# A change to a kernel

A Trainium2 kernel in raw Bass. Each change is traced through the code before it is run; then its result is given, and at the end why.

## The inputs

From the reference program:

~~~python
kernel_name = 'mk_seq_preln_d2_jaxref_r8_ba61b9'
~~~

The reference program's inputs, by name, type and shape:

~~~text
L0_attn_x: float32 [4, 1024, 128]
L0_attn_wq: float32 [128, 128]
L0_attn_bq: float32 [128]
L0_attn_wk: float32 [128, 128]
L0_attn_bk: float32 [128]
L0_attn_wv: float32 [128, 128]
L0_attn_bv: float32 [128]
L0_attn_wo: float32 [128, 128]
L0_attn_bo: float32 [128]
L0_ffn_Wqkv: float32 [6, 128, 3072]
L0_ffn_q_scale: float32 [6, 64]
L0_ffn_k_scale: float32 [6, 64]
L0_ffn_Wo: float32 [6, 1024, 128]
L0_ffn_ln_g: float32 [6, 128]
L0_ffn_ln_b: float32 [6, 128]
L0_ffn_W1: float32 [6, 128, 682]
L0_ffn_b1: float32 [6, 682]
L0_ffn_W2: float32 [6, 341, 128]
L0_ffn_b2: float32 [6, 128]
L1_attn_W_Q: float32 [128, 128]
L1_attn_W_K: float32 [128, 128]
L1_attn_W_V: float32 [128, 128]
L1_attn_W_O: float32 [128, 128]
L1_ffn_g1: float32 [128]
L1_ffn_g2: float32 [128]
L1_ffn_Wq: float32 [128, 128]
L1_ffn_Wkc: float32 [32, 128]
L1_ffn_Wvc: float32 [32, 128]
L1_ffn_Wo: float32 [128, 128]
L1_ffn_Wr: float32 [8, 128]
L1_ffn_expert_bias: float32 [8]
L1_ffn_sW1: float32 [128, 128]
L1_ffn_sW2: float32 [128, 128]
L1_ffn_sW3: float32 [128, 128]
L1_ffn_eW1: float32 [8, 128, 128]
L1_ffn_eW2: float32 [8, 128, 128]
L1_ffn_eW3: float32 [8, 128, 128]
~~~

## The kernel

This version passes the check below. Parts that the changes do not touch are left out, as marked.

~~~python
from collections import defaultdict
from contextlib import ExitStack
from itertools import cycle
import numpy as np
import concourse.bass as bass
from concourse import mybir
F32 = mybir.dt.float32
F32R = mybir.dt.float32r
BF16 = mybir.dt.bfloat16
U32 = mybir.dt.uint32
I32 = mybir.dt.int32
ACT = mybir.ActivationFunctionType
ALU = mybir.AluOpType
AX = mybir.AxisListType
P = 128
D = 128
BATCH, SEQ = 4, 1024
TILES = SEQ // P
NT = BATCH * TILES
BANK = 512
CHUNKS = SEQ // BANK
TPB = BANK // P
HEADS_PER_UNIT = 4
ROWS = P // HEADS_PER_UNIT
EPS_LN, EPS_RMS = 1e-5, 1e-6
PAUSE1, PAUSE2, CLOSED, ENDING, PREPARE = 2, 4, 3, 16, 24
MASKED = -1.0e30
DEPTH, LHEADS, LDIM, WINDOW = 6, 16, 64, 32
# ... lines 29 to 34 stand in the diff
ROUNDS, LAGS = 12, (0, 14, 23, 29)
FED_EVERY, OPENING_EVERY, PREPARING_EVERY = (3, 0), (4, 2), (6, 4)
FBLOCKS = [(k, min(P, FF - k)) for k in range(0, FF, P)]
DHEADS, DDIM = 4, 32
EXPERTS = 8
# ... lines 40 to 43 left out
    def wait_ge(self, semaphore, value):
        if value > self.passed.get(semaphore.name, 0):
            self.passed[semaphore.name] = value
            self.engine.wait_ge(semaphore, value)
class Tally:
    def __init__(self, semaphore):
        self.semaphore, self.count = semaphore, 0
    def step(self):
        self.count += 1
        return self.semaphore, 1
    def now(self):
        return self.semaphore, self.count
# ... lines 56 to 62 left out
        self.banks = [psum[:, n, :] for n in range(8)]
        self.filled = [self.semaphore(f"bank{n}_filled") for n in range(8)]
        self.emptied = [self.semaphore(f"bank{n}_emptied") for n in range(8)]
        self.fills = [0] * 8
        self.chain = Tally(self.semaphore("vector_chain"))
# ... lines 68 to 74 left out
        self.mean_var = self.sb(scope, "mean_var", [2, TILES, 2])
        self.spread = self.sb(scope, "spread", [2, TILES, 2])
# ... lines 77 to 84 left out
    def sb(self, scope, name, shape, dt=F32):
        return scope.enter_context(self.nc.sbuf_tensor(name, [P] + list(shape), dt))
    def place(self, order, rings):
        number, slot, counts = {}, {}, {}
        for step in order:
# ... lines 90 to 105 left out
        loaded, ones_set, turned = (self.semaphore(n) for n in ("dma_constants", "ones_set", "constants_cast"))
# ... lines 107 to 123 left out
        e, q, chain, mo = self.nc.vector, self.vector, self.chain, self.moments[:, slot]
# ... lines 125 to 127 left out
    def norm_root(self, slot, rms=False):
        e, q, chain = self.nc.vector, self.vector, self.chain
# ... lines 130 to 142 left out
    def norm_apply(self, slot, src, dst, done, rms=False):
        e, q, chain = self.nc.vector, self.vector, self.chain
# ... lines 145 to 153 left out
    def inverse_root(self, dst, src, tmp, done=None):
        e, q, chain = self.nc.vector, self.vector, self.chain
# ... lines 156 to 177 left out
def bcast(ap, axis, n):
    shape = list(ap.shape)
    return ap.unsqueeze(axis).to_broadcast(shape[:axis] + [n] + shape[axis:])
def by_tile(bank):
    return bank.rearrange("p (t d) -> p t d", t=TPB)
GAP, LATE, PROBS, SIDE = 6, 3, 12, -1
# ... lines 184 to 187 left out
    at = {}
    def put(slot, *step):
        at.setdefault(slot, []).append(step)
# ... lines 191 to 226 left out
    for slot in sorted(at):
        order.extend(sorted(at[slot], key=lambda step: rank.get(step[0], 4)))
    return order
def mha_stage(chip, name, w_names, biases, rot, causal, local=None):
    nc, ins, x, ident, banks = chip.nc, chip.ins, chip.x, chip.ident, chip.banks
    filled, emptied = chip.filled, chip.emptied
    dim, scale = 8, float(1.0 / np.sqrt(np.float32(8)))
# ... lines 234 to 236 left out
    number, slot = chip.place(order, dict(
        first=cycle((0, 1, 2)), **{kind: singles for kind in ("second", "weights", "turn_x", "project", "turn_k", "turn_q1",
                                                           "turn_q2", "turn_back", "turn_o", "conclude")}))
# ... lines 240 to 245 left out
    sem = chip.semaphores(name, "dma_weights dma_bias cleared top_cleared normed rotated biased zeroed k_split q_split "
                                "v_copied rounded shifted valued finished dma_blocks blocks_cast")
    with ExitStack() as scope:
        sb = lambda label, shape, dt=F32: chip.sb(scope, f"{name}_{label}", shape, dt)
# ... lines 250 to 254 left out
        prob = [sb(f"prob{n}", [BANK]) for n in range(PROBS)]
        top2 = [sb(f"top2_{n}", [TILES, CHUNKS, HEADS_PER_UNIT]) for n in range(2)]
        top = sb("top", [TILES, HEADS_PER_UNIT])
        ot, o, rsum = sb("ot", [SEQ]), sb("o", [TILES, D]), sb("rsum", [TPB, HEADS_PER_UNIT])
        w_qkv, w_out, raw = sb("w_qkv", [3 * D]), sb("w_out", [D]), sb("raw", [4, D])
        bias = sb("bias", [4 * D]) if biases else None
# ... lines 261 to 296 left out
                at, projected = slot["project", 0, tiles.stop - 1]
# ... lines 298 to 367 left out
                        q.wait_ge(sem["shifted"], i + 1)
# ... lines 369 to 515 left out
        def vector_():
# ... lines 517 to 534 left out
            for step in order:
# ... lines 536 to 561 left out
                    q.wait_ge(sem["shifted"], i - 1)
# ... lines 563 to 565 left out
                if kind == "shift":
# ... lines 567 to 572 left out
                    e.tensor_reduce(top[:, :, :], top2[i % 2][:, :, :, :].rearrange("p t c g -> p t g c"), AX.X, ALU.max,
                                    negate=True).then_inc(*chain.step())
# ... lines 575 to 579 left out
                    e.tensor_tensor(low, top[:, :, :], high.bitcast(F32), ALU.subtract).then_inc(sem["shifted"], 1)
# ... lines 581 to 610 left out
        def gpsimd_():
# ... lines 612 to 618 left out
            e.memset(qx[1][:, :, :, 3 * dim:ROWS].bitcast(F32), 0.0).then_inc(sem["cleared"], 1)
# ... lines 620 to 631 left out
            for step in order:
# ... lines 633 to 641 left out
                        q.wait_ge(sem["cleared"], 1)
# ... lines 643 to 646 left out
                if kind == "rotate":
# ... lines 648 to 652 left out
                    else:
                        q.wait_ge(sem["rounded"], 1)
                        e.tensor_tensor(kx[:, :, :, dim:2 * dim], heads(turn1, D, 2 * D), kx[:, :, :, 0:dim].bitcast(F32),
                                        ALU.subtract).then_inc(sem["k_split"], 1)
# ... lines 657 to 663 left out
                    if i:
                        q.wait_ge(sem["cleared"], 1)
                        e.memset(qx[i % 2][:, :, :, 3 * dim:3 * dim + 2].bitcast(F32), 0.0).then_inc(sem["zeroed"], 1)
                    if biases:
                        q.wait_ge(sem["normed"], i + 1)
                        e.tensor_tensor(rows(i), rows(i), bcast(bias[:, 3 * D:4 * D], 1, TILES),
                                        ALU.add).then_inc(sem["biased"], 1)
# ... lines 671 to 674 left out
        gpsimd_()
        chip.meet()
PERIOD = 15.8
FF_BEGINS, FF_SLOTS, NORM_PARTS, LAST_PROJECT = 8, 3, 2 * TPB + 4, 3
NORM_BEGINS, NORM_STEP, APPLY_BEGINS, APPLY_STEP, BIAS_BEGINS = 2.0, 0.55, 2.0, 0.6, 6.0
MOVE_X, PLACE_X, MOVE_F, PLACE_F, SHIFT_CUT = 5.0, 12.0, 7.0, 16.5, 112
ROTS = 6
# ... lines 682 to 688 stand in the diff
EARLY = 2
INVERT_PARTS = len(PIECES["invert"])
NORM_ROOT = 2 * TPB + 1
REST = 0.7
FF_PIECES = dict(fill=(15.99, 20.10, 24.25), empty=(17.52, 21.35, 24.51))
def local_order():
    events = []
    stream = [(l, b, t) for l in range(DEPTH) for b in range(BATCH) for t in range(TILES)]
    number = {place: i for i, place in enumerate(stream)}
    def put(period, time, *step):
        events.append((PERIOD * period + time, len(events), step))
# ... lines 700 to 704 left out
    for k, (moved, placed, turned) in enumerate((((-8, 1), (-8, 1.1), (-8, 2)), ((-4, 1), (1, PLACE_X), (2, 16.0)))):
# ... lines 706 to 710 left out
            put(*turned, "rest", "turn_x", 0, k, c)
# ... lines 712 to 718 stand in the diff
        begin = 4 * TILES * l
        if l:
            put(begin - 4 * TILES + FF_BEGINS + 4, 0, "load", l)
        for c, time in enumerate(PIECES["project"]):
            put(begin - 1 if l else -8, time + 1.2, "part_qk", l, c)
            put(begin - 1 if l else -8, time + 1.9, "rest_qk", l, c)
# ... lines 725 to 730 left out
        for n, part in enumerate(parts):
# ... lines 732 to 756 left out
        for n, step in enumerate(fills):
# ... lines 758 to 768 left out
        self.chip, self.sem = chip, chip.semaphores("b", "dma_small dma_qk dma_vo dma_kept entered")
# ... lines 770 to 772 left out
        self.turned = both[:, 3 * SEQ:5 * SEQ].rearrange("p (t d) -> p t d", t=TILES)
# ... lines 774 to 776 left out
        self.w_raw, self.w_v, w_o, base, scale, self.gain, self.lift, b1 = (
            both[:, int(end) - size:int(end)] for end, size in zip(ends, sizes))
        self.w_o = w_o.rearrange("p (c d) -> p c d", c=PAIRS)
        self.base_table = base.rearrange("p (t k d) -> p t k d", t=TILES, k=4)
        self.qk_scale = scale.rearrange("p (n l d) -> p n l d", n=2, l=DEPTH)
# ... lines 782 to 792 left out
        with self.chip.nc.allow_non_contiguous_dma(reason="parameters by feature, a few thousand words"):
# ... lines 794 to 803 left out
        chip, x = self.chip, self.chip.x
        e, q, chain = chip.nc.vector, chip.vector, chip.chain
# ... lines 806 to 813 left out
def local_stage(chip, local):
    nc, ins, x, y, ident, banks = chip.nc, chip.ins, chip.x, chip.y, chip.ident, chip.banks
    filled, emptied = chip.filled, chip.emptied
    window_mask, opening_mask = (chip.masks[:, 2 * P + 2 * WINDOW * k:2 * P + 2 * WINDOW * (k + 1)] for k in range(2))
    order, stream, tile = local_order()
    single = dict(turn_x=6, turn_f=6, up=6, down=6, out=7)
    paired = dict(project=0, turn=2, turn_w=2, fold=2)
    slot, ending = {}, cycle((6, 0, 1))
    for step in order:
        kind = step[0]
        if kind in ("turn_f", "up", "down") and step[1:3] == (DEPTH - 1, BATCH - 1):
# ... lines 825 to 835 left out
        elif kind in paired or kind in single and (kind != "out" or step[2] == 0):
# ... lines 837 to 839 left out
    nth, steps_of = {}, defaultdict(list)
    for step in order:
        steps_of[step[0]].append(step)
        nth[step] = len(steps_of[step[0]])
    all_of = lambda kind, i: max(nth.get((kind, i, c), 0) for c in range(4))
    earlier = lambda step, back: steps_of[step[0]][nth[step] - 1 - back][1:] if nth[step] > back else None
    number_of = lambda l, b: BATCH * l + b
    half_of = lambda l, b, h: CHUNKS * (BATCH * l + b) + h
    early = [("turn_x", 0, b, c) for b in range(2) for c in range(CHUNKS)]
# ... lines 849 to 861 stand in the diff
        w2 = [sb(f"w2_{n}", [len(FBLOCKS), D]) for n in range(2)]
        w_v, w_o = local.w_v, local.w_o
        w_vt = w_v[:, :].rearrange("p (a b) -> p a b", a=PAIRS)
        w_vo = [sb(f"w_vo{n}", [2 * PAIRS, D]) for n in range(2)]
        table = sb("table", [TILES, 4, LDIM])
        flat = x[:, :, :].rearrange("p t d -> p (t d)")
        part_of_x = [flat[:, BANK * n:BANK * (n + 1)] for n in range(8)]
        rot, prob = part_of_x[0:ROTS], [part.rearrange("p (s h k) -> p s h k", s=2, h=HPC) for part in part_of_x[ROTS:8]]
        square = [sb(f"square{n}", [BANK])[:, :] for n in range(2)]
        cross = [sb(f"cross{n}", [BANK])[:, :] for n in range(3)]
        norm = [sb(f"norm{n}", [2, 2 * LHEADS]) for n in range(2)]
        bounded = [sb(f"bounded{n}", [2 * LHEADS, 2]) for n in range(2)]
        xs_x, prev = ([sb(f"{label}{n}", [TILES, D]) for n in range(2)] for label in ("xs_x", "prev"))
        xs_f = sb("xs_f", [TILES, D])
        shifted = {what: sb(f"shifted_{what}", [TILES, D // 2]) for what in "xf"}
# ... lines 877 to 879 left out
        products = ((0, 0), (0, 1), (1, 0))
# ... lines 881 to 887 stand in the diff
        batch = lambda b: slice(TILES * b, TILES * (b + 1))
        half_batch = lambda b, h: slice(TILES * b + TPB * h, TILES * b + TPB * (h + 1))
        xst_of = lambda l, b: xst[(BATCH * l + b) % 2]
        xs_of = lambda what, k: xs_x[k % 2] if what == "x" else xs_f
        def sync_():
# ... lines 893 to 895 left out
            for step in order:
                kind = step[0]
                if kind == "load" and step[1]:
                    l = step[1]
                    q.wait_ge(sem["parted_up"], l)
# ... lines 901 to 908 left out
                    q.wait_ge(sem["parted_qk"], 4 * (l + 1))
# ... lines 910 to 920 left out
                if kind == "move":
                    l, b, what = step[1:4]
                    if what == "f":
# ... lines 924 to 927 left out
                        tiles, heads_of = slice(lo, lo + TPB), slice(lo + 1, min(lo + TPB + 1, TILES))
                    else:
                        u, tiles, heads_of = number_of(l, b), slice(0, TILES), slice(1, TILES)
# ... lines 931 to 935 left out
                    half, to = kept_y[:, 1, batch(b), :], shifted[what]
                    q.wait_ge(sem["cleared"], 4)
                    q.wait_ge(sem[f"placed_{what}"], u)
                    for lo, hi in ((0, SHIFT_CUT), (SHIFT_CUT, P - 1)):
                        e.dma_start(to[lo + 1:hi + 1, tiles, :], half[lo:hi, tiles, :]).then_inc(sem[f"dma_{what}"], 16)
                    e.dma_start(to[0:1, heads_of, :], half[P - 1:P, heads_of.start - 1:heads_of.stop - 1, :]).then_inc(
                        sem[f"dma_{what}"], 16)
                if kind == "behind":
                    k = number_of(*step[1:])
                    before, now = prev[k % 2], xs_x[k % 2]
                    q.wait_ge(sem["placed_x"], k + 1)
                    e.dma_start(before[WINDOW:P, :, :], now[0:P - WINDOW, :, :]).then_inc(sem["dma_prev"], 16)
                    e.dma_start(before[0:WINDOW, 1:TILES, :], now[P - WINDOW:P, 0:TILES - 1, :]).then_inc(sem["dma_prev"], 16)
            for c in range(4):
# ... lines 950 to 955 stand in the diff
            started = set()
            for step in order:
                kind, i = step[0], step[1] if len(step) > 1 else None
                n, use = slot.get(step, (None, None))
                if kind == "project":
                    l, b, t = stream[i]
# ... lines 962 to 964 left out
                    q.wait_ge(sem["parted_qk"], 4 * l + c + 1)
# ... lines 966 to 969 left out
                    made.then_inc(filled[n], 1)
# ... lines 971 to 977 stand in the diff
                    made.then_inc(filled[n], 1)
                if kind == "score":
                    l, b, t = stream[i]
# ... lines 981 to 985 left out
                    for odd in range(2 if step[2] == 0 else 0):
                        n, use = slot["score", i, odd]
                        half = slice(LDIM * odd, LDIM * (odd + 1))
# ... lines 989 to 995 left out
                    for p in range(4 * step[2], 4 * step[2] + 4):
                        for w in range(WPT):
# ... lines 998 to 1005 left out
                            for lo, to in spans:
                                for odd in range(2):
                                    half = slice(LDIM * odd, LDIM * (odd + 1))
# ... lines 1009 to 1022 left out
                    q.wait_ge(sem["blocked"], all_of("block", i))
# ... lines 1024 to 1077 left out
                if kind == "up":
                    l, b, c, part, f = step[1:]
                    lo, size = FBLOCKS[f]
                    q.wait_ge(sem["parted_f"], half_of(l, b, c) + 1)
                    q.wait_ge(sem["parted_up"], l + 1)
# ... lines 1083 to 1087 left out
                if kind == "down":
# ... lines 1089 to 1094 left out
                        made = e.matmul(banks[n][:, 0:D], hidden[0:size, f, P * t:P * (t + 1)],
                                        w2[l % 2][0:size, f, :], start=f == 0, stop=f == len(FBLOCKS) - 1)
# ... lines 1097 to 1102 stand in the diff
                kind, i = step[0], step[1] if len(step) > 1 else None
                n, use = slot.get(step, (None, None))
                full = kind == "empty" or kind == "turn_x" and step in early
                if kind == "empty":
                    kind, step = step[1], step[1:]
                    i, (n, use) = step[1], slot.get(step, (None, None))
                if kind == "square":
                    r, before = nth[step] - 1, earlier(step, 2)
                    n, use = slot["project", i, step[2]]
                    q.wait_ge(filled[n], use)
# ... lines 1113 to 1122 stand in the diff
                    pairs = slice(4 * (c % 2), 4 * (c % 2) + 4)
                    by_pair = banks[n].rearrange("p (a q) -> p a q", a=4)
                    q.wait_ge(filled[n], use)
                    if i > 1:
                        for odd in range(2):
                            at, scored = slot["score", i - 2, odd]
# ... lines 1129 to 1131 left out
                if kind == "part_qk":
# ... lines 1133 to 1136 left out
                        at, projected = slot["project", tile[l - 1, BATCH - 1, TILES - 1], c]
                        q.wait_ge(filled[at], projected)
                    e.copy(w_qk[0][:, columns], w_raw[:, columns]).then_inc(sem["high_qk"], 1)
                if kind == "part_up":
# ... lines 1141 to 1144 left out
                        q.wait_ge(filled[at], ended)
# ... lines 1146 to 1155 stand in the diff
                    q.wait_ge(filled[n], use)
                    if i:
                        at, summed = slot["out", i - 1, 0]
                        q.wait_ge(filled[at], summed)
                    e.copy(mixed[:, :, WINDOW * w:WINDOW * (w + 1)],
                           banks[n].rearrange("p (h q) -> p h q", h=2 * PAIRS)).then_inc(emptied[n], 1)
                if kind == "turn_x" and full:
# ... lines 1163 to 1168 left out
                    e.copy(xst[k % 2][0][:, BANK * c:BANK * (c + 1)], banks[n]).then_inc(sem["high_x"], 1)
                if kind == "turn_f" and full:
# ... lines 1171 to 1173 left out
                    q.wait_ge(sem["parted_f"], u)
                    e.activation(xnt[:, :], banks[n], ACT.Identity, bias=lift[:, l:l + 1],
                                 scale=gain[:, l:l + 1]).then_inc(emptied[n], 1)
# ... lines 1177 to 1180 left out
                    e.copy(xnt_parts[0][:, :], xnt[:, :]).then_inc(sem["high_f"], 1)
                if kind == "up" and full and step[4]:
# ... lines 1183 to 1186 left out
                    if k:
                        before = ("down", (k - 1) // (CHUNKS * BATCH), (k - 1) // CHUNKS % BATCH, (k - 1) % CHUNKS, TPB - 1)
                        at, ended = slot[before]
# ... lines 1190 to 1201 stand in the diff
                    q.wait_ge(sem["rooted"], half_of(l, b, t // TPB) + 1)
                    e.activation(xs_f[:, t, :], xs_f[:, t, :], ACT.Identity, bias=chip.spread[:, k % 2, t, 0:1],
                                 scale=chip.spread[:, k % 2, t, 1:2]).then_inc(sem["normed"], 1)
                if kind == "gelu":
                    l, b, c = step[1:]
# ... lines 1207 to 1212 stand in the diff
                at, u, tiles = k % 2, CHUNKS * k + h, slice(TPB * h, TPB * (h + 1))
                mo, mv, sd = chip.moments[:, at], chip.mean_var[:, at], chip.spread[:, at]
                root, mean, var, tmp = sd[:, tiles, 1], mv[:, tiles, 0], mv[:, tiles, 1], sd[:, tiles, 0]
# ... lines 1216 to 1218 left out
                elif part < 2 * TPB:
                    q.wait_ge(sem["norm_parts"], last * u + part - TPB + 1)
                    made = e.bn_aggr(mv[:, TPB * h + part - TPB, :], mo[:, TPB * h + part - TPB, :])
                else:
# ... lines 1223 to 1230 stand in the diff
            for step in order:
                kind, i = step[0], step[1] if len(step) > 1 else None
                n, use = slot.get(step, (None, None))
                if kind == "enter":
                    local.enter(i)
                if kind == "empty":
# ... lines 1237 to 1241 left out
                if kind == ("rest", "turn_x"):
                    l, b, c = step[1:]
                    high, low = (part[:, BANK * c:BANK * (c + 1)] for part in xst_of(l, b))
                    q.wait_ge(sem["high_x"], nth[step])
                    e.tensor_tensor(low, banks[n], high.bitcast(F32), ALU.subtract).then_inc(emptied[n], 1)
                if kind == ("rest", "turn_f"):
                    q.wait_ge(sem["high_f"], half_of(*step[1:]) + 1)
                    e.tensor_tensor(xnt_parts[1][:, :], xnt[:, :], xnt_parts[0][:, :].bitcast(F32),
                                    ALU.subtract).then_inc(sem["parted_f"], 1)
# ... lines 1251 to 1253 left out
                    q.wait_ge(sem["high_qk"], 4 * l + c + 1)
                    e.tensor_tensor(w_qk[1][:, columns], w_raw[:, columns], w_qk[0][:, columns].bitcast(F32),
                                    ALU.subtract).then_inc(sem["parted_qk"], 1)
                if kind == "rest_up":
                    q.wait_ge(sem["high_up"], step[1] + 1)
                    e.tensor_tensor(w1[1][:, :], up_raw, w1[0][:, :].bitcast(F32), ALU.subtract).then_inc(sem["parted_up"], 1)
                if kind == "rope":
# ... lines 1261 to 1265 left out
                    q.wait_ge(sem["squared"], nth["square", i, c])
# ... lines 1267 to 1269 left out
                    q.wait_ge(sem["table"], TILES * l + t + 1)
                    e.tensor_tensor(by_head(rot[r % ROTS]), by_head(banks[n]), bcast(table[:, t, k, :], 1, HPC),
                                    ALU.mult).then_inc(*chain.step())
                    if before:
                        q.wait_ge(sem["roped"], nth["add", *before])
                    e.tensor_tensor(by_head(cross[(nth[step] - 1) % 3]), by_head(banks[n]), bcast(table[:, t, k + 1, :], 1, HPC),
                                    ALU.mult).then_inc(emptied[n], 1)
                if kind == "sum_squares":
                    c = step[2]
# ... lines 1279 to 1295 stand in the diff
                    n, use = slot["score", i, c]
                    q.wait_ge(filled[n], use)
# ... lines 1298 to 1323 stand in the diff
                    if i:
                        for w in range(WPT):
                            at, gathered = slot["gather", i - 1, w]
                            q.wait_ge(filled[at], gathered)
                    e.transpose(prob_t[:, :, HPC * c:HPC * (c + 1), :], prob[c][:, :, :, :]).then_inc(sem["blocked"], 1)
                if kind == "join":
# ... lines 1330 to 1336 left out
                    e.tensor_tensor(rows, rows, by_half(banks[n][:, 0:D]), ALU.add).then_inc(emptied[n], 1)
                if kind in ("turn_w", "fold"):
# ... lines 1339 to 1343 left out
                    else:
                        l, odd, c = step[1:]
                        if l > 1:
                            at, ended = slot["out", tile[l - 2, BATCH - 1, TILES - 1], 0]
# ... lines 1348 to 1354 stand in the diff
                        q.wait_ge(sem["normed"], TPB * (half_of(l, b, h) - 2))
                    norm_part(number_of(l, b), h, part)
                if kind == ("emptied", "up") and not step[4]:
# ... lines 1358 to 1361 left out
                    e.scalar_tensor_tensor(out=hidden[0:size, f, :], in0=banks[n][0:size, :],
                                           scalar=b1[0:size, part, f, l:l + 1], in1=hidden[0:size, f, :],
                                           op0=ALU.add, op1=ALU.mult).then_inc(emptied[n], 1)
                if kind == ("emptied", "down"):
# ... lines 1366 to 1369 left out
                    e.tensor_tensor(rows, rows, by_half(banks[n][:, 0:D]), ALU.add).then_inc(emptied[n], 1)
        def gpsimd_():
            e, q, chain = nc.gpsimd, chip.gpsimd, chip.pool_chain
            for what in "xf":
                e.memset(shifted[what][0:1, 0, :], 0.0).then_inc(sem["cleared"], 1)
            for n in range(2):
# ... lines 1376 to 1383 stand in the diff
                    l, t = step[1:]
# ... lines 1385 to 1394 stand in the diff
                    k, done = number_of(l, b), sem[f"placed_{what}"]
                    rows, tiles, u = xs_of(what, k), slice(0, TILES), k
                    if what == "f":
                        h = step[4]
                        tiles, u = slice(TPB * h, TPB * (h + 1)), half_of(l, b, h)
# ... lines 1400 to 1402 left out
                    elif k > 1:
# ... lines 1404 to 1406 left out
                    e.tensor_copy(rows[:, tiles, 0:D // 2], kept_y[:, 0, batch(b), :][:, tiles, :]).then_inc(*chain.step())
                    q.wait_ge(*chain.now())
# ... lines 1409 to 1422 stand in the diff
                    q.wait_ge(sem["inverted"], INVERT_PARTS * (i + 1))
                    q.wait_ge(sem["roped"], nth["add", i, c])
                    e.tensor_tensor(rh, rh, bcast(norm[i % 2][:, 1, HPC * c:HPC * (c + 1)], 2, LDIM),
                                    ALU.mult).then_inc(sem["scaled"], 1)
                if kind == "weigh":
                    c = step[2]
# ... lines 1429 to 1435 stand in the diff
                    rows = kept_y[:, :, half_batch(b, h), :]
# ... lines 1437 to 1439 left out
                    e.tensor_tensor(rows, rows, bcast(by_half(b2[:, l, :]), 2, TPB), ALU.add).then_inc(sem["biased"], 1)
# ... lines 1441 to 1444 left out
        def give_back(b):
            chip.gpsimd.wait_ge(chip.x_dma[b], 32)
            rows = x[:, batch(b), :].rearrange("p t (h d) -> p h t d", h=2)
            nc.gpsimd.tensor_tensor(rows, rows, kept_y[:, :, batch(b), :], ALU.add).then_inc(sem["returned"], 1)
# ... lines 1449 to 1458 left out
SCORES, BEHIND, LAG, POWERS, ADDED = DHEADS * TILES, 8, 3, 12, 8
def shared_order():
    at = {}
    def put(slot, *step):
        at.setdefault(slot, []).append(step)
# ... lines 1464 to 1501 left out
    for slot in sorted(at):
        order.extend(sorted(at[slot], key=lambda step: rank.get(step[0], 5)))
    return order
def moe_stage(chip):
    nc, ins = chip.nc, chip.ins
    with ExitStack() as scope:
        sb = lambda label, shape, dt=F32: chip.sb(scope, f"d_{label}", shape, dt)
        n_w = EXPERTS + 1
        raw, turned = [sb(f"raw{k}", [n_w, D]) for k in range(3)], [sb(f"turned{k}", [n_w, D]) for k in range(3)]
        router_raw, router, bias = sb("router_raw", [D]), sb("router", [EXPERTS]), sb("bias", [EXPERTS])
# ... lines 1512 to 1523 left out
def shared_attention(chip, experts_raw, experts, router_raw, router, experts_loaded):
    nc, ins, x, y, ident, banks = chip.nc, chip.ins, chip.x, chip.y, chip.ident, chip.banks
    filled, emptied = chip.filled, chip.emptied
    scale, width = float(1.0 / np.sqrt(np.float32(DDIM))), D + 2 * DDIM
    order = shared_order()
    side = cycle((3, 4, 5))
    number, slot = chip.place(order, dict(
        first=cycle((0, 1, 2)), **{kind: side for kind in ("second", "weights", "router", "expert", "turn_x", "project",
# ... lines 1532 to 1536 left out
    sem = chip.semaphores("d", "dma_weights cleared normed normed_rms k_split q_split v_copied shifted valued added "
                               "summed taken copied finished")
    with ExitStack() as scope:
        sb = lambda label, shape, dt=F32: chip.sb(scope, f"d_{label}", shape, dt)
# ... lines 1541 to 1544 left out
        prob = [sb(f"prob{n}", [BANK]) for n in range(POWERS)]
# ... lines 1546 to 1847 left out
def moe_experts(chip, turned, router, bias, gains, numbers):
# ... lines 1849 to 1857 left out
    with ExitStack() as scope:
# ... lines 1859 to 2020 left out
        def gpsimd_():
            e, q = nc.gpsimd, chip.gpsimd
            for step in order:
# ... lines 2024 to 2034 left out
                elif c == CHUNKS - 1:
                    before, summed = slot["down", b, expert, 0]
# ... lines 2037 to 2044 left out
def rotary_constants():
# ... lines 2046 to 2052 left out
    cos_c, sin_c = np.cos(ang), np.sin(ang)
    sign = np.array([-1] * 4 + [1] * 4, f)
    small = np.concatenate([cos_a, sin_a * sign, cos_c, sin_c * sign], -1)
    half = np.arange(0, LDIM, 2, dtype=f)
    freqs = t[:, None] * (f(1.0) / f(10000.0) ** (half / f(LDIM)))[None, :]
    base = (half + f(0.4 * LDIM)) / f(1.4 * LDIM)
# ... lines 2059 to 2066 stand in the diff
def mask_constants():
    i = np.arange(P)
    causal_qk = np.where(i[:, None] < i[None, :], MASKED, 0.0)
    q, k = np.arange(WINDOW)[:, None], np.arange(2 * WINDOW)[None, :] - WINDOW
    window = np.where((q < k) | (q > k + WINDOW), MASKED, 0.0)
    first = np.where(k < 0, MASKED, window)
# ... lines 2073 to 2076 left out
def block_constants():
    masks = mask_constants()
    blocks = [masks[:, P * n:P * (n + 1)].reshape(4, ROWS, P).transpose(1, 0, 2) for n in range(3)]
    return np.ascontiguousarray(np.tile(np.concatenate(blocks, 1).reshape(ROWS, -1), (4, 1)))
def constants():
    small, local = rotary_constants()
    return dict(c_small=small, c_local=local, c_masks=mask_constants(), c_blocks=block_constants())
def build(nc, ins, out, stages="ABCD"):
    with ExitStack() as scope:
        chip = Chip(nc, ins, scope)
        chip.constants()
        with ExitStack() as first_stages:
            local = LocalParts(chip, first_stages)
# ... lines 2090 to 2115 left out
~~~

## The check

Each version is built for the chip and then run in the instruction-level simulator with its race detector on. The run must end, and the outputs must be finite and agree with the reference within bounds. A version can fail by a data race, a semaphore race, a deadlock, NaN or inf, wrong values, a read of memory that it has not written, or a refusal by the build. The simulator fills memory that was never written with NaN and refuses most reads of bytes that still belong to an earlier tile.

## Change 1, to the kernel above

~~~diff
--- before.py
+++ after.py
@@ -29,6 +29,7 @@
 INNER = LHEADS * LDIM
 FF = int(D * 4 * 2 / 3)
 QK_SCALE = 8.0
+SQUARES_UP, LEAST_SQUARES = 2.0 ** 16, 1e-24
 WPT = P // WINDOW
 HPC = BANK // LDIM
 PAIRS = LHEADS // 2
@@ -682,7 +683,7 @@
 PIECES = dict(
     project=(0.29, 2.26, 8.62, 12.22), square=(3.47, 8.24, 10.89, 13.29), rope=(4.23, 10.44, 11.24, 15.80),
     sum_squares=(9.15, 11.10, 12.42, 15.72), add=(12.15, 16.43, 18.41, 19.63), invert=(14.25, 15.94, 16.10),
-    scale=(18.56, 19.37, 19.62, 27.79), turn=(18.81, 20.62, 23.32, 29.42), copy_turned=(20.83, 23.54, 26.19, 30.02),
+    scale=(19.62, 27.79), turn=(18.81, 20.62, 23.32, 29.42), copy_turned=(20.83, 23.54, 26.19, 30.02),
     score=(30.62, 32.29), top=(34.55, 34.71), less=(35.28, 35.71), exp=(35.59, 36.09),
     sum=(36.29, 36.51), invert_sum=(36.39, 37.10), weigh=(36.53, 37.46), block=(37.59, 39.49),
     gather=(43.67,), spread=(42.51, 42.52, 43.74, 47.20), out=(49.64, 51.29, 52.13, 52.87), join=(54.63,))
@@ -712,7 +713,7 @@
     for i, (l, b, t) in enumerate(stream):
         for kind, times in PIECES.items():
             for c, time in enumerate(times):
-                put(i, time, kind, i, c)
+                put(i, time, kind, i, 2 + c if kind == "scale" else c)
         if b == BATCH - 1 and l + 1 < DEPTH:
             put(i, max(PIECES["add"]) + 0.5, "table", l + 1, t)
     for l in range(DEPTH):
@@ -849,13 +850,13 @@
     last_up = lambda l, b, c: ("up", l, b, c, 0, len(FBLOCKS) - 1)
     last_ff = lambda l, b: ("down", l, b, CHUNKS - 1, TPB - 1)
     sem = dict(local.sem, **chip.semaphores("b", "dma_b2 dma_up dma_ff0 dma_ff1 dma_x dma_f dma_prev placed_x placed_f "
-                               "high_qk parted_qk high_up parted_up high_x high_f parted_f table squared summed roped inverted scaled powered weighed topped totalled norm_parts "
+                               "high_qk parted_qk high_up parted_up high_x high_f parted_f table squared summed roped inverted scaled lessened weighed topped totalled norm_parts "
                                "blocked biased rooted normed gelu cleared sums returned"))
     kept, kept_y = local.kept, local.kept_y
     with ExitStack() as scope:
         sb = lambda label, shape, dt=F32: chip.sb(scope, f"b_{label}", shape, dt)
         gain, lift, b1, qk_scale, base_table = local.gain, local.lift, local.b1, local.qk_scale, local.base_table
-        b2 = sb("b2", [DEPTH, D])
+        b2, less_scale = sb("b2", [DEPTH, D]), sb("less_scale", [2, DEPTH, LDIM // 2])
         w_raw, up_raw = local.w_raw, local.w_raw[:, 0:2 * FF]
         w_qk = [sb(f"w_qk_{part}", [2 * INNER], F32R) for part in ("high", "low")]
         w1 = [sb(f"w1_{part}", [2 * FF], F32R) for part in ("high", "low")]
@@ -881,7 +882,7 @@
         q_t = [sb(f"q_t{n}", [PAIRS, P]) for n in range(2)]
         k_t, mixed = sb("k_t", [PAIRS, 3, P]), sb("mixed", [2 * PAIRS, P])
         prob_t = sb("prob_t", [2, 2 * PAIRS, WINDOW])
-        stat = [sb(f"stat{n}", [3, HPC]) for n in range(4)]
+        stat = [sb(f"stat{n}", [2, HPC]) for n in range(4)]
         hidden = sb("hidden", [len(FBLOCKS), BANK])
         by_head = lambda a: a.rearrange("p (h d) -> p h d", h=HPC)
         per_head = lambda a: bcast(bcast(a, 1, 2), 3, WINDOW)
@@ -950,6 +951,8 @@
                 at, turned = slot["turn", len(stream) - 1, c]
                 q.wait_ge(filled[at], turned)
             for b in range(BATCH):
+                if b == BATCH - 1:
+                    q.wait_ge(sem["blocked"], all_of("block", len(stream) - 1))
                 e.dma_start(x[:, batch(b), :], kept[:, batch(b), :]).then_inc(chip.x_dma[b], 16)
         def tensor_():
             e, q = nc.tensor, chip.tensor
@@ -971,7 +974,10 @@
                 if kind == "turn":
                     c = step[2]
                     r = rot[(4 * i + c) % ROTS]
-                    q.wait_ge(sem["scaled"], nth["scale", i, c])
+                    if c < 2:
+                        q.wait_ge(sem["roped"], nth["add", i, c])
+                    else:
+                        q.wait_ge(sem["scaled"], nth["scale", i, c])
                     q.wait_ge(emptied[n], use - 1)
                     for p in range(4):
                         made = e.transpose(banks[n][:, P * p:P * (p + 1)], r[:, P * p:P * (p + 1)], ident[:, :])
@@ -1097,6 +1103,7 @@
                     made.then_inc(filled[n], 1)
         def scalar_():
             e, q = nc.scalar, chip.scalar
+            e.preload_act_table_set("natural_log_exp_and_others")
             q.wait_ge(sem["dma_small"], 176)
             q.wait_ge(sem["cleared"], 7)
             for step in order:
@@ -1113,10 +1120,16 @@
                     if before:
                         q.wait_ge(sem["summed"], nth["sum_squares", *before])
                     e.activation(square[r % 2], banks[n], ACT.Square).then_inc(sem["squared"], 1)
-                if kind == "invert" and step[2] == 0:
-                    q.wait_ge(sem["summed"], all_of("sum_squares", i))
-                    q.wait_ge(sem["inverted"], INVERT_PARTS * i)
-                    e.activation(bounded[i % 2][:, :, 0], norm[i % 2][:, 0, :], ACT.Sqrt).then_inc(sem["inverted"], 1)
+                if kind == "invert" and step[2] > 0:
+                    nm = norm[i % 2]
+                    q.wait_ge(sem["inverted"], INVERT_PARTS * i + step[2])
+                    if step[2] == 1:
+                        made = e.activation(nm[:, 1, :], nm[:, 0, :], ACT.Ln, scale=SQUARES_UP)
+                    else:
+                        if i > 1:
+                            q.wait_ge(sem["lessened"], 2 * (i - 1))
+                        made = e.activation(nm[:, 1, :], nm[:, 1, :], ACT.Exp, scale=-0.5)
+                    made.then_inc(sem["inverted"], 1)
                 if kind == "copy_turned":
                     c = step[2]
                     n, use = slot["turn", i, c]
@@ -1146,10 +1159,16 @@
                     e.copy(w1[0][:, :], up_raw).then_inc(sem["high_up"], 1)
                 if kind == "exp":
                     c = step[2]
-                    pr = prob[c]
-                    at, shifted = slot["score", i, c]
-                    q.wait_ge(emptied[at], shifted)
-                    e.activation(pr[:, :, :, :], pr[:, :, :, :], ACT.Exp).then_inc(sem["powered"], 1)
+                    j = 2 * i + c
+                    n, use = slot["score", i, c]
+                    scores = banks[n].rearrange("p (s h k) -> p s h k", s=2, h=HPC)
+                    q.wait_ge(sem["lessened"], nth["less", i, c])
+                    if i:
+                        q.wait_ge(sem["blocked"], nth["block", i - 1, c])
+                    for h in range(HPC):
+                        made = e.activation(prob[c][:, :, h, :], scores[:, :, h, :], ACT.Exp, bias=stat[j % 4][:, 0, h:h + 1],
+                                            scale=norm[i % 2][:, 1, HPC * c + h:HPC * c + h + 1])
+                    made.then_inc(emptied[n], 1)
                 if kind == "spread":
                     w = step[2]
                     n, use = slot["gather", i, w]
@@ -1190,12 +1209,16 @@
                         q.wait_ge(filled[at], ended)
                     e.activation(hidden[0:size, f, :], banks[n][0:size, :], ACT.Identity,
                                  bias=b1[0:size, part, f, l:l + 1]).then_inc(emptied[n], 1)
-                if kind == "norm" and step[4] == NORM_ROOT:
+                if kind == "norm" and step[4] in (NORM_ROOT, NORM_ROOT + 1):
                     l, b, h, part = step[1:]
                     slot_of, tiles = number_of(l, b) % 2, slice(TPB * h, TPB * (h + 1))
                     q.wait_ge(sem["norm_parts"], (NORM_PARTS - 1) * half_of(l, b, h) + part)
-                    e.activation(chip.spread[:, slot_of, tiles, 0], chip.mean_var[:, slot_of, tiles, 1],
-                                 ACT.Sqrt).then_inc(sem["norm_parts"], 1)
+                    if part == NORM_ROOT:
+                        made = e.activation(chip.spread[:, slot_of, tiles, 0], chip.mean_var[:, slot_of, tiles, 1], ACT.Ln)
+                    else:
+                        made = e.activation(chip.spread[:, slot_of, tiles, 1], chip.spread[:, slot_of, tiles, 0], ACT.Exp,
+                                            scale=-0.5)
+                    made.then_inc(sem["norm_parts"], 1)
                 if kind == "apply":
                     l, b, t = step[1:]
                     k = number_of(l, b)
@@ -1207,6 +1230,7 @@
                     at, moved = slot["up", l, b, c, 1, len(FBLOCKS) - 1]
                     q.wait_ge(emptied[at], moved)
                     e.activation(hidden[:], hidden[:], ACT.Gelu).then_inc(sem["gelu"], 1)
+                    e.preload_act_table_set("natural_log_exp_and_others")
         def vector_():
             e, q, chain = nc.vector, chip.vector, chip.chain
             def norm_part(k, h, part):
@@ -1223,8 +1247,6 @@
                     q.wait_ge(sem["norm_parts"], last * u + part)
                     if part == 2 * TPB:
                         made = e.scalar_tensor_tensor(out=var, in0=var, scalar=EPS_LN, in1=var, op0=ALU.add, op1=ALU.max)
-                    elif part == NORM_ROOT + 1:
-                        made = e.reciprocal(root, tmp)
                     else:
                         made = e.scalar_tensor_tensor(out=tmp, in0=mean, scalar=-1.0, in1=root, op0=ALU.mult, op1=ALU.mult)
                 made.then_inc(sem["rooted" if part == last else "norm_parts"], 1)
@@ -1279,17 +1301,15 @@
                     r = nth["square", i, c] - 1
                     q.wait_ge(sem["squared"], r + 1)
                     if i > 1:
+                        q.wait_ge(sem["inverted"], INVERT_PARTS * (i - 2) + 1)
+                    e.tensor_reduce(bounded[i % 2][:, HPC * c:HPC * (c + 1), 0], by_head(square[r % 2]), AX.X,
+                                    ALU.add).then_inc(sem["summed"], 1)
+                if kind == "invert" and step[2] == 0:
+                    q.wait_ge(sem["summed"], all_of("sum_squares", i))
+                    q.wait_ge(sem["inverted"], INVERT_PARTS * i)
+                    if i > 1:
                         q.wait_ge(sem["scaled"], all_of("scale", i - 2))
-                    e.tensor_reduce(norm[i % 2][:, 0, HPC * c:HPC * (c + 1)], by_head(square[r % 2]), AX.X,
-                                    ALU.add).then_inc(sem["summed"], 1)
-                if kind == "invert" and step[2] > 0:
-                    nm = norm[i % 2]
-                    q.wait_ge(sem["inverted"], INVERT_PARTS * i + step[2])
-                    if step[2] == 1:
-                        made = e.tensor_reduce(nm[:, 0, :], bounded[i % 2][:, :, :], AX.X, ALU.max)
-                    else:
-                        made = e.reciprocal(nm[:, 1, :], nm[:, 0, :])
-                    made.then_inc(sem["inverted"], 1)
+                    e.tensor_reduce(norm[i % 2][:, 0, :], bounded[i % 2][:, :, :], AX.X, ALU.max).then_inc(sem["inverted"], 1)
                 if kind == "top":
                     c = step[2]
                     j = 2 * i + c
@@ -1298,26 +1318,25 @@
                     if i > 1:
                         q.wait_ge(sem["weighed"], nth["weigh", i - 2, c])
                     e.tensor_reduce(stat[j % 4][:, 0, :], banks[n].rearrange("p (s h k) -> p h s k", s=2, h=HPC), AX.XY,
-                                    ALU.max).then_inc(sem["topped"], 1)
+                                    ALU.max, negate=True).then_inc(sem["topped"], 1)
                 if kind == "less":
+                    c = step[2]
+                    j = 2 * i + c
+                    q.wait_ge(sem["topped"], nth["top", i, c])
+                    q.wait_ge(sem["inverted"], INVERT_PARTS * (i + 1))
+                    e.tensor_tensor(stat[j % 4][:, 0, :], stat[j % 4][:, 0, :], norm[i % 2][:, 1, HPC * c:HPC * (c + 1)],
+                                    ALU.mult).then_inc(sem["lessened"], 1)
+                if kind == "sum":
                     c = step[2]
                     j = 2 * i + c
                     n, use = slot["score", i, c]
-                    q.wait_ge(sem["topped"], nth["top", i, c])
-                    if i:
-                        q.wait_ge(sem["blocked"], nth["block", i - 1, c])
-                    e.tensor_tensor(prob[c][:, :, :, :], banks[n].rearrange("p (s h k) -> p s h k", s=2, h=HPC),
-                                    per_head(stat[j % 4][:, 0, :]), ALU.subtract).then_inc(emptied[n], 1)
-                if kind == "sum":
-                    c = step[2]
-                    j = 2 * i + c
-                    q.wait_ge(sem["powered"], nth["exp", i, c])
+                    q.wait_ge(emptied[n], use)
                     e.tensor_reduce(stat[j % 4][:, 1, :], prob[c][:, :, :, :].rearrange("p s h k -> p h s k"), AX.XY,
                                     ALU.add).then_inc(sem["totalled"], 1)
                 if kind == "invert_sum":
                     j = 2 * i + step[2]
                     q.wait_ge(sem["totalled"], nth["sum", i, step[2]])
-                    e.reciprocal(stat[j % 4][:, 2, :], stat[j % 4][:, 1, :]).then_inc(sem["sums"], 1)
+                    e.reciprocal(stat[j % 4][:, 1, :], stat[j % 4][:, 1, :]).then_inc(sem["sums"], 1)
                 if kind == "block":
                     c = step[2]
                     q.wait_ge(sem["weighed"], nth["weigh", i, c])
@@ -1348,7 +1367,7 @@
                             q.wait_ge(filled[at], ended)
                         e.tensor_copy(w_vo[l % 2][:, HPC * odd + 4 * c:HPC * odd + 4 * (c + 1), :],
                                       banks[n].rearrange("p (a d) -> p a d", a=4)).then_inc(emptied[n], 1)
-                if kind == "norm" and step[4] != NORM_ROOT:
+                if kind == "norm" and step[4] not in (NORM_ROOT, NORM_ROOT + 1):
                     l, b, h, part = step[1:]
                     if part == 0:
                         q.wait_ge(sem["placed_f"], half_of(l, b, h) + 1)
@@ -1376,8 +1395,11 @@
                 e.memset(prev[n][0:WINDOW, 0, :], 0.0).then_inc(sem["cleared"], 1)
             e.memset(hidden[:], 0.0).then_inc(sem["cleared"], 1)
             for n in range(2):
-                e.memset(bounded[n][:, :, 1], 1e-12).then_inc(sem["cleared"], 1)
+                e.memset(bounded[n][:, :, 1], LEAST_SQUARES).then_inc(sem["cleared"], 1)
             q.wait_ge(sem["dma_small"], 176)
+            e.tensor_scalar(less_scale[:, :, :, :], qk_scale[:, :, :, LDIM // 2:LDIM], -1.0, None,
+                            ALU.mult).then_inc(*chain.step())
+            q.wait_ge(*chain.now())
             for step in order:
                 kind, i = step[0], step[1] if len(step) > 1 else None
                 if kind == "table":
@@ -1385,10 +1407,14 @@
                     if l:
                         at, roped = slot["project", tile[l - 1, BATCH - 1, t], 3]
                         q.wait_ge(emptied[at], roped)
+                    first, second = slice(0, LDIM // 2), slice(LDIM // 2, LDIM)
                     for k in (0, 2):
-                        for half in (slice(0, LDIM // 2), slice(LDIM // 2, LDIM)):
-                            made = e.tensor_tensor(table[:, t, k:k + 2, half], base_table[:, t, k:k + 2, :],
-                                                   bcast(qk_scale[:, k // 2, l, half], 1, 2), ALU.mult)
+                        e.tensor_tensor(table[:, t, k:k + 2, first], base_table[:, t, k:k + 2, :],
+                                        bcast(qk_scale[:, k // 2, l, first], 1, 2), ALU.mult)
+                        e.tensor_tensor(table[:, t, k, second], base_table[:, t, k, :], qk_scale[:, k // 2, l, second],
+                                        ALU.mult)
+                        made = e.tensor_tensor(table[:, t, k + 1, second], base_table[:, t, k + 1, :],
+                                               less_scale[:, k // 2, l, :], ALU.mult)
                     made.then_inc(sem["table"], 1)
                 if kind == "place":
                     l, b, what = step[1:4]
@@ -1409,14 +1435,12 @@
                     e.tensor_copy(rows[:, tiles, D // 2:D], shifted[what][:, tiles, :]).then_inc(done, 1)
                 if kind == "add":
                     c = step[2]
-                    r, half = 4 * i + c, LDIM // 2
+                    r = 4 * i + c
                     at, crossed = slot["project", i, c]
-                    rh, xh = by_head(rot[r % ROTS]), by_head(cross[(nth["rope", i, c] - 1) % 3])
+                    halves = lambda a: a.rearrange("p (h s d) -> p h s d", h=HPC, s=2)
+                    turned, crossing = halves(rot[r % ROTS]), halves(cross[(nth["rope", i, c] - 1) % 3])
                     q.wait_ge(emptied[at], crossed)
-                    e.tensor_tensor(rh[:, :, 0:half], rh[:, :, 0:half], xh[:, :, half:LDIM],
-                                    ALU.subtract).then_inc(*chain.step())
-                    e.tensor_tensor(rh[:, :, half:LDIM], rh[:, :, half:LDIM], xh[:, :, 0:half],
-                                    ALU.add).then_inc(sem["roped"], 1)
+                    e.tensor_tensor(turned, turned, crossing[:, :, ::-1, :], ALU.add).then_inc(sem["roped"], 1)
                 if kind == "scale":
                     c = step[2]
                     rh = by_head(rot[(4 * i + c) % ROTS])
@@ -1429,7 +1453,7 @@
                     j = 2 * i + c
                     pr = prob[c]
                     q.wait_ge(sem["sums"], nth["invert_sum", i, c])
-                    e.tensor_tensor(pr[:, :, :, :], pr[:, :, :, :], per_head(stat[j % 4][:, 2, :]),
+                    e.tensor_tensor(pr[:, :, :, :], pr[:, :, :, :], per_head(stat[j % 4][:, 1, :]),
                                     ALU.mult).then_inc(sem["weighed"], 1)
                 if kind == "bias":
                     l, b, h = step[1:]
@@ -2059,8 +2083,9 @@
     power = (t - SEQ // 2) / f(WINDOW // 2)
     scale = base[None, :] ** power[:, None]
     cos, sin = np.cos(freqs), np.sin(freqs)
-    local = np.concatenate([cos * scale * f(QK_SCALE), sin * scale * f(QK_SCALE),
-                            cos / scale, sin / scale], -1)
+    root = f(SQUARES_UP ** 0.5)
+    local = np.concatenate([cos * scale * f(QK_SCALE) * root, sin * scale * f(QK_SCALE) * root,
+                            cos / scale * root, sin / scale * root], -1)
     by_tile = lambda a: np.ascontiguousarray(
         a.astype(f).reshape(TILES, P, -1).transpose(1, 0, 2).reshape(P, -1))
     return by_tile(small), by_tile(local)
~~~

### Trace

1. Hunks in order.
- `SQUARES_UP`, `LEAST_SQUARES` constants; `scale` keeps two times, renumbered `2 + c`.
- Semaphore `powered` becomes `lessened`; new tile `less_scale [2, 6, 32]`; `stat` goes from 3 rows to 2.
- sync: one more wait on `blocked` before the last `x` load.
- PE `turn`: c < 2 waits `roped`, c ≥ 2 waits `scaled`.
- ACT: table preload twice; `invert` parts 1 and 2 (Ln, Exp); `exp` now reads the score bank, 8 instructions, with per-head bias and scale; the LayerNorm root by Ln and Exp.
- DVE: `sum_squares` into `bounded`; `invert` part 0 takes the max; `top` negated; `less` is [P, 8]; `sum` waits `emptied`; reciprocal in place.
- Pool: `bounded` memset, `less_scale`, new table signs, one-instruction `add`, `weigh` reads row 1.
- Constants: both cos/sin pairs times 256.

2. Norm arithmetic. The squares come from `banks[n]`, before the table, so they are unscaled. Exp(-0.5·Ln(65536·s)) is 1/(256·sqrt(s)). Rotated q and k carry the extra 256, so one factor per side cancels it. The floor 1e-24 times 65536 is about 6.6e-20, an ordinary fp32 number. The algebra holds.

3. Rotation signs. The old code took the first half minus crossed second half, and the second half plus crossed first half. Now table row k+1, second half, uses `less_scale = -qk_scale`, so `cross[second]` is negated, and adding `crossing[:, :, ::-1, :]` gives the same results. `less_scale` is written by Pool with `chain` and waited at once, before any `table`. The reversed view needs one partition step and three free dimensions with a negative middle step. The Trainium skill gives operands step/count pairs and does not forbid a negative free step. The in-place operand `turned` has identical positions, and `cross` is another tile.

4. Does `nm[:, 1, :]` get overwritten too early? Ln at part 1 of tile i writes it, while the `lessened` wait stands only at part 2. For i=2, the readers of slot 0 are `scale`, `less` and `exp` of tile 0. `scale`: DVE part 0 waits `scaled` all_of i-2, and Ln waits for that part. `less`: ACT had already waited `lessened` at nth["less", 0, c] before its own `exp(0, c)`, placed at period time 36.09, ahead of tile 2's Ln at 2·15.8+15.94=47.54. `exp`: DVE `sum(0, c)` waited `emptied[n], use`, and stands before tile 2's part 0 on DVE, whose increment Ln waits for. All three readers are ordered.

5. `bounded[i % 2]`: tile i's reduce waits `inverted` ≥ 3(i-2)+1, which part 0 of tile i-2 raised; 3 = len of `invert`. `norm[:, 0, :]` was read by Ln of i-2; DVE's `less(i-2)` waited `inverted` ≥ 3(i-1), which covers it. `inverted` is raised strictly in part order: 3i by the previous tile, then DVE, ACT, ACT. No ambiguous wait.

6. `exp` hazards. It waits `lessened` nth["less", i, c], and `less` waited `topped` and `inverted` 3(i+1). So the bank read by DVE `top` is over before ACT reads it, and bias and scale are ready. `prob[c]` is free after `blocked` of i-1. The last of eight instructions raises `emptied[n]` once, replacing the old `less` increment, so counts hold. ACT is strict FIFO. `sum` waits `emptied[n], use`; the in-place reciprocal waits `totalled`; `weigh` waits `sums`.

7. `turn`: c=0,1 waits `roped` nth["add", i, c]; c=2,3 waits `scaled`, renumbered 2, 3, so `nth["scale", i, c]` exists. Pool `scale` indexes `rot[(4*i+c) % ROTS]` with c = 2, 3, that is k. `all_of("scale", i)` uses `.get(…, 0)`, so missing c=0,1 does no harm. The rope lines guarding `rot` are left out.

8. Which q head does each score column belong to? Removing the q scaling makes `exp` supply it as `norm[i % 2][:, 1, HPC * c + h]`. `norm` is in projected-column order: `bounded[:, HPC*c:HPC*(c+1), 0]` reduces `by_head(square)`, where chunk c holds heads 8c..8c+7. `scale` for k uses that order correctly.

9. `turn` transposes `r[:, P*p:P*(p+1)]`: 128 columns are two neighbouring heads, so partitions 0-63 hold head 2p and 64-127 head 2p+1. `copy_turned` puts chunk c at pairs 4(c%2)..+4 of `q_t [PAIRS, P]`. Thus pair p, half `odd`, is head 2p+odd of the projected order.

10. Which bank receives it? `score` opens both banks at its first step: `for odd in range(2 if step[2] == 0 else 0): n, use = slot["score", i, odd]` with `half = slice(LDIM * odd, …)`, then runs pairs 4·step..+3 in each step for both halves. The bank index is tied to `odd`. The Trainium skill says different row tiles must not write one PSUM bank at the same time, which fits one bank per half. The output side agrees: `prob_t[:, :, HPC*c:HPC*(c+1), :]` meets `w_vo[l % 2][:, HPC*odd+4*c: …]`, an odd-major head order. The matmul's own output line is left out, but these lines agree.

11. So bank c, entry h, is head 2h+c. `exp` scales it by norm 8c+h. By hand: c=0, h=0: head 0, norm 0, right. c=0, h=1: head 2, norm 1, wrong. c=0, h=7: head 14, norm 7. c=1, h=0: head 1, norm 8. c=1, h=7: head 15, norm 15, right. Fourteen of 16 heads use another head's 1/|q|. `less` uses the same wrong slice, so the bias remains minus the max times the same scale; the softmax stays normalised and finite, with a wrong temperature.

12. Does that show? Earlier q was normalised per own head in `scale`, so temperatures were exact. Norms of different heads of one token differ by a noticeable fraction, and this occurs in each of 6 layers, in a kernel that splits weights into high and low F32R parts for accuracy. A visible numeric error is expected.

13. The rest. Mask -1e30 times an ordinary positive norm stays finite. The LayerNorm Ln then Exp run through `norm_parts` in order, and DVE excludes both parts. `blocked` on the last batch covers `prob`, which is parts 6 and 7 of `x`, batch 3. `preload_act_table_set` is unknown in legality; nothing printed speaks against it.

14. Weighing: ordering, counts and algebra close. The head index in `exp` and `less` does not fit the odd-major score banks, on every schedule, and leads to finite wrong values. The remaining doubt is the unseen score output line.

Verdict before the run: it gives wrong values (chance of passing: 13 in 100).

### Result

The version deadlocked.

~~~text
DeadlockException: Deadlock detected!
simulate(): machine quiescent with 17 timeline(s) still parked — deadlock:
  Core 0: DVE waits for an instruction of its own.
  Core 0: DVE is stuck at I-54896 (TensorReduce, kernel.py:1312): b_summed (Sem169) is 3 and must be >= 4. DVE I-54898 (TensorReduce, kernel.py:1305) would add 1, but comes 1 instruction after this wait, on the same engine; 764
~~~

## Trying a fix

DVE stands at line 1312, the `ALU.max` reduce of `invert` part 0, with `b_summed` at 3 and 4 required; the missing increment belongs to line 1305, the `sum_squares` reduce later on DVE. The message is cut after "764". `PIECES` places part 0 at 14.25, after the sums at 9.15, 11.10 and 12.42 but before the fourth at 15.72. This was harmless while ACT ran part 0; the change moved it to DVE and kept its time. Part 0 needs a time between 15.72 and Ln's 15.94. Dropping the wait would read an unfinished row, so the time is moved. No other printed move between engines has this slip. The wrong head index that trace steps 8 to 11 found in `exp` and `less` would show next, so both take entry 2h+c.

~~~diff
--- before.py
+++ after.py
@@ -683,5 +683,5 @@
 PIECES = dict(
     project=(0.29, 2.26, 8.62, 12.22), square=(3.47, 8.24, 10.89, 13.29), rope=(4.23, 10.44, 11.24, 15.80),
-    sum_squares=(9.15, 11.10, 12.42, 15.72), add=(12.15, 16.43, 18.41, 19.63), invert=(14.25, 15.94, 16.10),
+    sum_squares=(9.15, 11.10, 12.42, 15.72), add=(12.15, 16.43, 18.41, 19.63), invert=(15.75, 15.94, 16.10),
     scale=(19.62, 27.79), turn=(18.81, 20.62, 23.32, 29.42), copy_turned=(20.83, 23.54, 26.19, 30.02),
     score=(30.62, 32.29), top=(34.55, 34.71), less=(35.28, 35.71), exp=(35.59, 36.09),
@@ -1168,5 +1168,5 @@
                     for h in range(HPC):
                         made = e.activation(prob[c][:, :, h, :], scores[:, :, h, :], ACT.Exp, bias=stat[j % 4][:, 0, h:h + 1],
-                                            scale=norm[i % 2][:, 1, HPC * c + h:HPC * c + h + 1])
+                                            scale=norm[i % 2][:, 1, 2 * h + c:2 * h + c + 1])
                     made.then_inc(emptied[n], 1)
                 if kind == "spread":
@@ -1325,5 +1325,6 @@
                     q.wait_ge(sem["topped"], nth["top", i, c])
                     q.wait_ge(sem["inverted"], INVERT_PARTS * (i + 1))
-                    e.tensor_tensor(stat[j % 4][:, 0, :], stat[j % 4][:, 0, :], norm[i % 2][:, 1, HPC * c:HPC * (c + 1)],
+                    by_odd = norm[i % 2][:, 1, 0:LHEADS].rearrange("p (h o) -> p o h", o=2)
+                    e.tensor_tensor(stat[j % 4][:, 0, :], stat[j % 4][:, 0, :], by_odd[:, c, :],
                                     ALU.mult).then_inc(sem["lessened"], 1)
                 if kind == "sum":
~~~

At 15.75 all four sums precede part 0 on DVE. Its other waits, `inverted` 3i and `scaled` of tile i-2, come from steps at 0.30 and -3.81 of the same period, so no circle remains there. `INVERT_PARTS` stays 3. The strided norm view has eight entries for each bank and matches the odd-major banks. Left-out lines, such as the score output, and the accuracy of the Ln and Exp roots remain risks, but a pass is likely. Chance of passing: 82 in 100.

The patched version passed the check.

The simulator run passed (the patched version was not run on a chip). It confirms that the three hunks together suffice: one moves the time of part 0, and two mend the head index. Neither mend was run alone, and the order of heads in the score banks rests partly on left-out lines. The patch cures the wait and gives up only the early place of part 0, 14.25. By the printed times another mend is possible, which was not run: the fourth sum between its square at 13.29 and 14.25. "Part 0 needs a time between 15.72 and Ln's 15.94" is half true: Ln waits for `inverted`, so 15.94 is no strict limit.

## Why change 1 failed

A wait cannot be met by a later instruction of its own in-order queue. The rule comes from the message and the code; the Trainium skill's PSUM page calls the VectorE queue strict FIFO, so a chip would hang too.

In the earlier kernel the same early wait stood on ACT (`e.activation(bounded…, ACT.Sqrt)`), and it did not hold up the DVE queue that raised the count.

The trace in hindsight. Step 5 left out the deciding question: "`inverted` is raised strictly in part order: 3i by the previous tile, then DVE, ACT, ACT. No ambiguous wait." That order of increments is what the code asks for, but the step never asked whether the neighbouring wait on `summed` could be met from DVE's own queue. Step 4 placed tile 2's steps by the times in `PIECES`, yet no step compared 14.25 with 15.72, both printed, within one tile. Step 14's "ordering, counts and algebra close" does not hold as to ordering. The verdict "it gives wrong values" named the wrong failure: the run deadlocked before its outputs could be compared.

The head-index fault of steps 8 to 11 was reasoned from the code, and its count of 14 wrong heads of 16 follows from the odd-major order that the printed lines point to; the score output line is left out. The patched version does not have it: it reads `2 * h + c` and `by_odd[:, c, :]`. Its numeric effect was not run, since no run had the wrong index without the deadlock.

To carry over. When a step moves to another engine in a kernel that orders work by a time table, list for each of its waits the instruction that raises the semaphore; if that now sits on the same engine, or itself waits for a step there, compare the two times on that engine.
